# Bidirectional gated scan layers with normalisation, then a GELU feed-forward block

A Trainium2 kernel in raw Bass, and a series of changes to it. Each change is traced through the code, then its result is given.

Jobs of batch, direction and layer pass through a software pipeline whose loop is `for s in SLOTS`: the tensor engine makes gate products and transposes, the scalar engine applies sigmoid, tanh and normalisation, and the vector engine blends, scans and takes statistics. Each activation is held as a high part `AH` and a remainder `AL`, taken by the scalar and vector engines in turn from the same PSUM bank, or from `xbuf` for the inputs of batches 2 and up. Five PSUM banks form a ring; `BANK` numbers their users in a fixed order, and `claim(n)` makes the tensor engine wait before it reuses a bank. Tables such as `HIGHS`, `LOWS`, `RESID` and `T2N` turn the intended order of calls into semaphore counts, so a table that disagrees with the order in which its engine really increments can release a wait too early. After the scans, the feed-forward part runs with GELU on 32 units of 128 tokens.

## The inputs

The reference program's inputs, by name, type and shape:

~~~text
x: float32 [8, 512, 512]
ctx_1024: float32 [8, 512, 512]
cond_1024: float32 [8, 512]
L0_xcond_fusion_W: float32 [512, 1024]
L0_xcond_fusion_b: float32 [512]
L0_xcond_ln_gamma: float32 [512]
L0_xcond_ln_beta: float32 [512]
L0_ffn_W_fc: float32 [2048, 512]
L0_ffn_ln_w: float32 [2048]
L0_ffn_ln_b: float32 [2048]
L0_ffn_W_proj: float32 [512, 2048]
~~~

## The kernel

This version passes the check below. Parts that the changes do not touch are left out, as marked.

~~~python
from contextlib import ExitStack
import concourse.bass as bass
from concourse import mybir
F32 = mybir.dt.float32
F32R = mybir.dt.float32r
BF16 = mybir.dt.bfloat16
F16 = mybir.dt.float16
ALU = mybir.AluOpType
ACT = mybir.ActivationFunctionType
AX_X = mybir.AxisListType.X
RADD = bass.bass_isa.ReduceOp.add
NB = 8
S = 512
HID = 2048
L = 4
KC = 4
EPS = 1e-5
NU = 4 * NB
NC = HID // 128
NX1 = 9
LIFT = 2.0 ** 23
FALL_AT = (2, 3, 12)
LAST_ADDS = (0, 1, 2, 7)
LEFT = NB * NC - 2 - len(FALL_AT)
def behind(j):
    c = j - (NB - 1) * NC
    return None if j < 2 or c in FALL_AT else j - 2 - sum(f <= c for f in FALL_AT)
BUFFER = [j % 3 if j < (NB - 1) * NC else (j - (NB - 1) * NC + 3) % 8 for j in range(NB * NC)]
FORMER = [max([i for i in range(j) if BUFFER[i] == BUFFER[j]], default=None) for j in range(NB * NC)]
FUSE_AT = (2, 5, 8, 11)
JOBS = [
# ... lines 32 to 40 left out
NJ = len(JOBS)
JOB = {j: k for k, j in enumerate(JOBS)}
FIRST = [JOB[(b, 0, 0)] for b in range(NB)]
ORDER = [0, 1, None] + list(range(2, NJ))
SLOTS = range(6, len(ORDER) + 5)
TAILS = [(b, d, l) for b, dd, l in JOBS for d in ((0, 1) if l == 0 else (dd,))]
TAIL = {t: n for n, t in enumerate(TAILS)}
def place(t):
    return 2 * (t[0] % 2) + t[1]
def job(s):
    return ORDER[s] if 0 <= s < len(ORDER) else None
def tail(s):
    return None if job(s) is None or job(s) == NJ - 1 else TAIL[JOBS[job(s)]]
def tail_b(s):
    return TAIL[(JOBS[job(s)][0], 1, 0)] if job(s) is not None and JOBS[job(s)][2] == 0 else None
def batch(s):
    return JOBS[job(s)][0] if job(s) is not None and JOBS[job(s)][2] == 0 else None
def even(b):
    return b is not None and b % 2 == 0
def measured(s):
    if even(batch(s + 5)):
        return batch(s + 5)
    return batch(s + 3) + 1 if even(batch(s + 3)) else None
LAST = len(TAILS) - 1
RING_SLOT = [("B", "b", 3, 2), ("B", "f", 2, 0), ("B", "f", 2, 1), ("B", "b", 3, 3), ("B", "f", 2, 2), ("B", "f", 2, 3),
    ("B", "b", 3, 1), ("B", "b", 3, 0), ("T", "f", 1, 0), ("T", "b", 1, 0), ("T", "b", 2, 1), ("T", "f", 1, 1)]
NORM_SLOT = [("b", 4, 0), ("f", 4, 1), ("f", 3, 0), ("b", 4, 1)]
FEAT_SLOT = [("b", 5, 2), ("f", 4, 0), ("f", 4, 1), ("b", 5, 3), ("f", 4, 2), ("f", 4, 3), ("b", 5, 1), ("b", 5, 0)]
LOW_SLOT = [("f", 4, 0), ("f", 4, 1), ("b", 5, 3), ("f", 4, 2), ("f", 4, 3), ("b", 5, 1), ("b", 5, 0), ("b", 4, 2)]
STAT_SLOT = [("f", 3, 0), ("b", 3, 0), ("b", 4, 1), ("f", 3, 1)]
INV_SLOT = [("f", 4, 1), ("f", 3, 0), ("b", 4, 1), ("b", 3, 0)]
START_RING = [("x", 0, 0), ("x", 0, 1), ("x", 0, 2), ("x", 0, 3), ("V", 1), ("V", 2), ("x", 1, 2), ("x", 1, 0),
    ("x", 1, 1), ("x", 1, 3), ("V", 3), ("T", 0, 0), ("T", 0, 1), ("T", 1, 1), ("T", 1, 0), ("h", 0, 0), ("h", 0, 1),
    ("W", 1), ("W", 2), ("h", 0, 2), ("h", 0, 3), ("h", 1, 3), ("h", 1, 0), ("h", 1, 2), ("h", 1, 1), ("T", 3, 1),
    ("T", 2, 1), ("T", 2, 0), ("T", 3, 0), ("G", 0), ("W", 3), ("h", 2, 1), ("h", 2, 2), ("h", 2, 0), ("h", 2, 3),
    ("h", 3, 2), ("h", 3, 3), ("h", 3, 1), ("T", 4, 0), ("h", 3, 0), ("T", 4, 1), ("h", 4, 0), ("h", 4, 1),
    ("h", 4, 2), ("h", 4, 3), ("T", 5, 0), ("T", 5, 1)]
START_NORM = [("x", 0, 0), ("x", 1, 0), ("h", 0, 0), ("h", 0, 1), ("h", 1, 1), ("h", 1, 0), ("h", 3, 1), ("h", 2, 1),
    ("h", 2, 0), ("h", 3, 0)]
START_FEAT = [("x", 0, 0), ("x", 0, 2), ("x", 0, 1), ("x", 0, 3), ("x", 1, 0), ("x", 1, 1), ("x", 1, 2), ("x", 1, 3),
    ("h", 0, 1), ("h", 0, 0), ("h", 0, 2), ("h", 0, 3), ("h", 1, 0), ("h", 1, 3), ("h", 1, 2), ("h", 1, 1),
    ("h", 2, 2), ("h", 2, 0), ("h", 2, 1), ("h", 2, 3)]
START_LOW = [("x", 0, 0), ("x", 0, 1), ("x", 0, 2), ("x", 0, 3), ("x", 1, 0), ("x", 1, 1), ("x", 1, 2), ("x", 1, 3),
    ("h", 0, 0), ("h", 0, 1), ("h", 0, 2), ("h", 0, 3), ("h", 1, 0), ("h", 1, 2), ("h", 1, 3), ("h", 1, 1),
    ("h", 2, 0), ("h", 2, 1), ("h", 2, 2), ("h", 2, 3), ("h", 3, 2)]
START_STAT = [("h", 0, 0), ("h", 0, 1), ("h", 1, 1), ("h", 1, 0), ("h", 3, 1), ("h", 2, 1), ("h", 2, 0), ("h", 3, 0)]
START_INV = [("h", 0, 0), ("h", 0, 1), ("h", 1, 1), ("h", 1, 0), ("h", 3, 1), ("h", 2, 1), ("h", 2, 0), ("h", 3, 0)]
WEIGHT_D = [(0, 1), (0, 0), (1, 0), (2, 1), (3, 1), (3, 3), (3, 2)]
WEIGHT_P = [(0, 2), (0, 3), (1, 3), (2, 0), (1, 2), (1, 1), (2, 3), (3, 0), (2, 2)]
def subject(who, s):
    return tail(s) if who == "f" else tail_b(s) if who == "b" else batch(s)
def order(first, pattern):
    out = list(first)
# ... lines 94 to 97 left out
    return out
def layer(b):
    return -1 if b[0] == "x" else TAILS[b[1]][2]
SUM_SLOT = 23
ROW_SLOT = (4, 7)
USERS = []
# ... lines 104 to 118 left out
BANK = {u: n for n, u in enumerate(USERS)}
T1N = {u: n for n, u in enumerate(u for u in USERS if u[0] == "T")}
T2N = {u: n for n, u in enumerate(u for u in USERS if u[0] in "xh")}
NBACK = len(T2N)
NORMED = {u: n + 1 for n, u in enumerate(u for u in order(START_NORM, NORM_SLOT) if 0 <= layer(u) < 3)}
HIGHS = {u: n + 1 for n, u in enumerate(u for u in order(START_FEAT, FEAT_SLOT) if layer(u) < 3)}
RESID = {u: n + 1 for n, u in enumerate(u for u in order(START_FEAT, FEAT_SLOT) if 0 <= layer(u) < 3)}
LOWS = {u: n + 1 for n, u in enumerate(u for u in order(START_LOW, LOW_SLOT) if layer(u) < 3)}
STATS = {u: n + 1 for n, u in enumerate(order(START_STAT, STAT_SLOT) + [("h", LAST, 0), ("h", LAST, 1)])}
INVS = {u: n + 1 for n, u in enumerate(order(START_INV, INV_SLOT) + [("h", LAST, 0), ("h", LAST, 1)])}
SHIFTS = {u: n + 1 for n, u in enumerate(u for u in INVS if layer(u) < 3)}
NTOK = {}
# ... lines 131 to 133 left out
NTOK_OF = list(NTOK)
ADDS = [sum(4 * (JOBS[j][2] > 0) for j in range(k + 1)) for k in range(NJ)]
BY_ROW = (1, 2, 3)
NPREP = 40
PREP0 = 16
ABS0 = 6
MADE = [2 * n if n < 8 else n + 8 for n in range(NPREP)]
def pixart_block(nc, x, xt, wt, cond, fwt, fb, gamma, beta, fct, lnw, lnb, pjt, out):
    wfu = nc.dram_tensor("wfu_scratch", [2, 128, 8, 512], F32, kind="Internal").ap()
    wfc = nc.dram_tensor("wfc_scratch", [128, KC, 4, 512], F32, kind="Internal").ap()
    rows_hbm = nc.dram_tensor("rows_scratch", [3, 512], F32, kind="Internal").ap()
    sums_hbm = nc.dram_tensor("sums_scratch", [6, 512], F32, kind="Internal").ap()
    xrow_hbm = nc.dram_tensor("xrow_scratch", [NB, 2, 512], F32, kind="Internal").ap()
    wpj = nc.dram_tensor("wpj_scratch", [128, NC, 512], F32, kind="Internal").ap()
    hs = nc.dram_tensor("hs_scratch", [NB, 128, 2 * KC, S], F32, kind="Internal").ap()
    ctx, p0, p1, p2, p3, p4 = ExitStack(), ExitStack(), ExitStack(), ExitStack(), ExitStack(), ExitStack()
    def sb(stack, name, shape, dt=F32):
        return stack.enter_context(nc.sbuf_tensor(name, shape, dt))
    def sem(name):
        return ctx.enter_context(nc.semaphore(name))
# ... lines 154 to 179 left out
    RAW = []
# ... lines 181 to 188 left out
    WH, WL = [], []
# ... lines 190 to 192 left out
    AH, AL = {}, {}
# ... lines 194 to 196 left out
    H = [sb(p1, f"H{s}", [128, KC, S]) for s in range(4)]
# ... lines 198 to 225 left out
    FUH = sb(p2, "FUH", [128, 8, 512], F32R)
    FUL = sb(p2, "FUL", [128, 8, 512], F32R)
    FCA = sb(p2, "FCA", [128, 2, 4, 512], F32R)
    PJA = sb(p2, "PJA", [128, 8, 512], F32R)
    FCB = sb(p2, "FCB", [128, 2, 4, 512], F32R)
# ... lines 231 to 233 left out
    PJB = sb(p2, "PJB", [128, 8, 512], F32R)
# ... lines 235 to 247 left out
    c1 = sb(p2, "c1", [128, 512])
    x1 += [sb(p2, f"x1{i}", [128, 512]) for i in range(4, 8)] + [x18]
    gh += [xh[0][:, k, :] for k in range(4)] + [hch[0][:, 0:4, :].rearrange("p a t -> p (a t)")]
    gl += [glx[:, k, :] for k in range(4)] + [hcl[0][:, 0:4, :].rearrange("p a t -> p (a t)")]
    FC = [FCA[:, k, :, :].rearrange("p c n -> p (c n)") for k in range(2)]
    FC += [FCB[:, k, :, :].rearrange("p c n -> p (c n)") for k in range(2)]
    FC16 = [FC[k].bitcast(BF16)[:, 1::2] for k in range(4)]
    PJ = [PJA[:, k, :] for k in range(8)] + [PJB[:, k, :] for k in range(8)]
    p2.close()
    ps = ctx.enter_context(nc.psum_tensor("ps", [128, 8, 512], F32))
    PS = [ps[:, i, :] for i in range(8)]
    GATE = PS[0:3]
    RING_PS = [(7, 3, 4, 5, 6)[(i - BANK[("F", 3, 1)]) % 5] for i in range(5)]
    RING = [PS[i] for i in RING_PS]
    def two_banks(n):
        return ps[:, RING_PS[n % 5]:RING_PS[n % 5] + 2, :]
    TURNED, HIDDEN, PROJ = PS[0], (PS[1], PS[7]), PS[3:7]
    FUSED = {(u, h): RING[BANK[("F", u, h)] % 5] if u < 4 else PS[2] for u in range(NU) for h in range(2)}
    x_v = x.rearrange("b (i p) d -> b p i d", p=128)
    xt_v = xt.rearrange("b (k p) t -> b p k t", p=128)
    xrow_v = xrow_hbm.rearrange("b r (i p) -> b r p i", p=128)
    fct_v = fct.rearrange("(k p) (c n) -> p k c n", p=128, n=512)
    pjt_v = pjt.rearrange("(k p) n -> p k n", p=128)
    fwt_v = fwt.rearrange("(k p) n -> p k n", p=128)
    PIECES = [fct_v[:, k, c, :] for k in range(4) for c in range(4)] + [pjt_v[:, k, :] for k in range(16)]
    SOURCE = [fwt_v[:, k, :] for k in range(8)] + PIECES
    HOME = [wfu[i, :, k, :] for k in range(8) for i in range(2)]
    HOME += [wfc[:, k, c, :] for k in range(4) for c in range(4)] + [wpj[:, k, :] for k in range(16)]
    s_gp, s_fr = sem("s_gp"), sem("s_fr")
    s_bp, s_tot, s_mm, s_t1, s_t2 = sem("s_bp"), sem("s_tot"), sem("s_mm"), sem("s_t1"), sem("s_t2")
    f_fu, f_t1, f_fc, f_pj, f_st, f_cc = (
        sem(n) for n in ("f_fu", "f_t1", "f_fc", "f_pj", "f_st", "f_cc"))
# ... lines 280 to 319 left out
    def stored(t):
        return 16 * (t[0] // 2 + 1)
    @block.tensor
    def _(e):
        def claim(n):
# ... lines 325 to 341 left out
            else:
                e.wait_ge(s_al, LOWS[u])
        def shift(l):
            n = BANK[("W", l)]
# ... lines 346 to 358 left out
        def add_up():
            n = BANK[("M",)]
            claim(n)
            e.wait_ge(s_ss, 2)
            e.matmul(RING[n % 5][:, 0:2], ones[:].broadcast_to([128, 128]), ssum[:], start=True, stop=True).then_inc(s_tot, 1)
        def add_rows(h):
            n = BANK[("G", h)]
# ... lines 366 to 371 left out
        def mm(k, m):
            if k is None:
                return
            b, d, l = JOBS[k]
            s, i = place(JOBS[k]), 4 * k + m
            if i >= 3:
                e.wait_ge(s_sc, i - 2)
            n = 0
            for q in range(KC):
                if m == 0 and l == 0 and b >= 2:
                    e.wait_ge(s_xl, 2 * (b - 2) + 1 + q // 2)
                elif m == 0:
                    e.wait_ge(s_al, LOWS[("x", b, q) if l == 0 else ("h", TAIL[(b, d, l - 1)], q)])
                    if k == JOB[(0, 0, l)]:
                        if l == 0:
                            e.wait_ge(s_wa if q in (0, 3) else s_w0, (1, 1, 2, 2)[q])
                        else:
                            e.wait_ge(s_wh, 4 * l - 3 + q)
                        if (l, q) in WEIGHT_P:
                            e.wait_ge(s_wp, WEIGHT_P.index((l, q)) + 1)
                        else:
                            e.wait_ge(s_wd, WEIGHT_D.index((l, q)) + 1)
                for w, a in ((WH[l], AH[s]), (WL[l], AH[s]), (WH[l], AL[s])):
                    r = e.matmul(GATE[i % 3][:], w[:, q, m * 128:(m + 1) * 128], a[:, q, :], start=(n == 0), stop=(n == 11))
                    n += 1
            r.then_inc(s_mm, 1)
        def tokens(tau, pr):
            if tau is None:
                return
            t = TAILS[tau]
            s, k = place(t), JOB[(t[0], 0, 0)] if t[2] == 0 else JOB[t]
            if t[2] > 0:
                e.wait_ge(s_v, ADDS[k])
            elif t[1] == 0:
                e.wait_ge(s_sf, 4 * t[0] + 4)
            else:
                e.wait_ge(s_sc, 4 * k + 4)
            for i in range(2):
                n, c = BANK[("T", tau, pr, i)], (2 * pr + i) * 128
                claim(n)
                for m in range(KC):
                    r = e.transpose(RING[n % 5][:, m * 128:(m + 1) * 128], H[s][:, m, c:c + 128], ident[:])
                r.then_inc(s_t1, 1)
        def back(what, idx, m):
            if idx is None or layer((what, idx)) == 3:
                return
            n, w = BANK[(what, idx, m)], NTOK[(what, idx)] % 2
            if what == "h":
                e.wait_ge(s_nt, 2 * max(NORMED[("h", idx, 0)], NORMED[("h", idx, 1)]))
            else:
                e.wait_ge(s_xn, 4 * idx + 2)
            claim(n)
            for i in range(4):
                r = e.transpose(RING[n % 5][:, i * 128:(i + 1) * 128], ntok[w][:, i, m * 128:(m + 1) * 128], ident[:])
            r.then_inc(s_t2, 1)
        def unread(n):
            for i in range(n):
                e.transpose(GATE[2][:, 0:128], ident[:], ident[:])
        def first_back():
            for h in range(2):
# ... lines 432 to 434 left out
                for m in range(KC):
# ... lines 436 to 438 left out
                    if h == 1:
                        r.then_inc(s_t2, 1)
            unread(6)
        def fuse(u, h):
# ... lines 443 to 477 left out
        def fc_three_tiles():
            e.wait_ge(f_xh, 3)
            e.wait_ge(f_xl, 3)
            e.wait_ge(d_fc, 32)
            fc_of_first(slice(0, 384))
        def fc(j):
# ... lines 484 to 487 left out
            if j == 0:
                fc_of_first(slice(384, 512)).then_inc(f_fc, 1)
                return
            if j == 1:
# ... lines 492 to 588 left out
        back("h", 2, 2)
        back("h", 2, 0)
        mm(3, 0)
        back("h", 2, 3)
        mm(3, 1)
        back("h", 3, 2)
        back("h", 3, 3)
        mm(3, 2)
        back("h", 3, 1)
        tokens(4, 0)
        back("h", 3, 0)
        mm(3, 3)
        tokens(4, 1)
        mm(4, 0)
        mm(4, 1)
        back("h", 4, 0)
        back("h", 4, 1)
        back("h", 4, 2)
        back("h", 4, 3)
        mm(4, 2)
        tokens(5, 0)
        tokens(5, 1)
        mm(4, 3)
        for s in SLOTS:
            if s in ROW_SLOT:
                add_rows(ROW_SLOT.index(s))
            if s == SUM_SLOT:
                add_up()
            mm(job(s), 0)
            back("h", tail_b(s - 3), 2)
            mm(job(s), 1)
            back("h", tail(s - 2), 0)
            back("h", tail(s - 2), 1)
# ... lines 622 to 670 left out
    def _(e):
        def high_weights(k):
            e.wait_ge(d_w[0][k], 16)
            e.activation(WH[0][:, k, :], RAW[0][:, k, :], ACT.Copy).then_inc(s_wa, 1)
        def split(l, k):
            e.wait_ge(d_w[l][k], 16)
            if l == 1 and k == 0:
                e.wait_ge(d_c, 48)
            e.activation(WH[l][:, k, :], RAW[l][:, k, :], ACT.Copy, scale=gam[:, k:k + 1]).then_inc(s_wh, 1)
        def gates(k, m):
            if k is None:
                return
            b, d, l = JOBS[k]
            i = 4 * k + m
            c = i % 3
            bias = condt if l == 0 else cnd
            e.wait_ge(s_mm, i + 1)
            if i >= 5 and JOBS[(i - 5) // 4][2] == 0:
                e.wait_ge(s_sc, i - 5 + 1)
            if i >= 5 and JOBS[(i - 5) // 4][2] > 0:
                e.wait_ge(s_v, ADDS[(i - 5) // 4] - 3 + (i - 5) % 4)
            if i == 0:
                e.wait_ge(s_nc, 1)
            if m == 0 and l > 0 and k == JOB[(0, 0, l)]:
                e.wait_ge(s_cn, 2 * l)
            e.activation(yb[i % 5][:], GATE[c][:], ACT.Sigmoid, bias=ncnd[:, l, m:m + 1], scale=-1.0).then_inc(s_y, 1)
            e.activation(GATE[c][:], GATE[c][:], ACT.Tanh, bias=bias[:, l, m:m + 1]).then_inc(s_t, 1)
        def norm(tau, pr):
            if tau is None or layer(("h", tau)) == 3:
                return
            p, w = ("h", tau, pr), NTOK[("h", tau)]
            r = (STATS[p] - 1) % 8
            e.wait_ge(s_nb, SHIFTS[p])
            if w >= 2 and NORMED[p] < NORMED[("h", tau, 1 - pr)]:
                e.wait_ge(s_t2, max(T2N[(*NTOK_OF[w - 2], m)] for m in range(KC)) + 1)
            for i in range(2):
                e.activation(ntok[w % 2][:, 2 * pr + i, :], RING[BANK[("T", tau, pr, i)] % 5][:], ACT.Identity,
                             bias=nbp[:, r, i:i + 1], scale=rsp[:, r, i:i + 1]).then_inc(s_nt, 1)
        def norm_x(b):
            if b is None:
# ... lines 711 to 714 left out
            if w >= 2:
                e.wait_ge(s_t2, max(T2N[(*NTOK_OF[w - 2], m)] for m in range(KC)) + 1)
            for i in (0, 2) if b == 0 else range(4):
                if b == 0:
                    e.wait_ge(s_xb, i // 2 + 1)
                e.activation(ntok[w % 2][:, i, :], (xbuf1 if b == 1 else xbuf)[:, i, :], ACT.Identity, bias=nb[:, b % 2, i:i + 1],
                             scale=rs[:, b % 2, i:i + 1]).then_inc(s_xn, 1)
                if b == 0:
                    high_weights(3 * (i // 2))
        def feature(what, idx, m):
            if idx is None or layer((what, idx)) == 3:
                return
            u = (what, idx, m)
            n, s = BANK[u] % 5, 2 * (idx % 2) if what == "x" else place(TAILS[idx])
            e.wait_ge(s_t2, T2N[u] + 1)
            if what == "h":
                e.activation(H[s][:, m, :], RING[n][:], ACT.Identity, bias=bet[:, m:m + 1],
                             scale=gam[:, m:m + 1]).then_inc(s_h, 1)
            e.activation(AH[s][:, m, :], RING[n][:], ACT.Copy).then_inc(s_ah, 1)
        def high_x(b, h):
            if b is None:
                return
            s, p = 2 * (b % 2), slice(2 * h, 2 * h + 2)
            e.wait_ge(s_xk, 4 * (b - 2) + 2 * h + 2)
            if h == 0:
                e.wait_ge(s_mm, 4 * JOB[(b - 2, 0, 3)] + 4)
            e.activation(AH[s][:, p, :], xbuf[:, p, :], ACT.Copy).then_inc(s_xh, 1)
        def feature_pair(idx, p):
            if idx is None or layer(("h", idx)) == 3:
                return
            n, s = BANK[("h", idx, 2 * p)], place(TAILS[idx])
            for m in (2 * p, 2 * p + 1):
                e.wait_ge(s_t2, T2N[("h", idx, m)] + 1)
                e.activation(H[s][:, m, :], RING[BANK[("h", idx, m)] % 5][:], ACT.Identity, bias=bet[:, m:m + 1],
                             scale=gam[:, m:m + 1]).then_inc(s_h, 1)
            if RING_PS[n % 5] < 7:
                e.activation(AH[s][:, 2 * p:2 * p + 2, :], two_banks(n), ACT.Copy).then_inc(s_ah, 2)
                return
            for m in (2 * p, 2 * p + 1):
                e.activation(AH[s][:, m, :], RING[BANK[("h", idx, m)] % 5][:], ACT.Copy).then_inc(s_ah, 1)
        def absolute(n):
            e.wait_ge(d_ab[n % 2], 16 * (n // 2) + 16)
            e.activation(stg2[n % 2][:], stg2[n % 2][:], ACT.Abs, accum_out=asum[:, n:n + 1]).then_inc(s_abs, 1)
        def high(n):
            r = MADE[n]
            e.wait_ge(s_ct, n + 1)
            if n == 0:
                e.wait_ge(d_row, 16 * 3)
            if r >= 3:
                e.wait_ge(d_res[r % 3], 16 * (r // 3))
            e.activation(res[r % 3][:], raw[n % 2][:], ACT.Copy).then_inc(s_ph, 1)
        def take_row(l):
            e.wait_ge(s_fr, BY_ROW.index(l) + 1)
            e.activation(bw[l], RING[BANK[("V", l)] % 5][:], ACT.Copy).then_inc(s_rc, 1)
        def sign(n):
            r = MADE[n]
            e.wait_ge(s_pl, n + 1)
            e.wait_ge(d_res[r % 3], 16 * (r // 3))
            e.activation(res[r % 3][:], stg2[n % 2][:], ACT.Sign).then_inc(s_sg, 1)
        def made(s):
            if PREP0 < s <= PREP0 + 8:
                high(s - PREP0 - 1)
            if PREP0 + 8 < s <= PREP0 + NPREP:
                sign(s - PREP0 - 1)
        def sizes(s, i):
            if ABS0 <= s < ABS0 + 16:
                absolute(2 * (s - ABS0) + i)
        def whole(u):
# ... lines 783 to 786 left out
            if u == 0:
                e.wait_ge(s_mm, 4 * JOB[(7, 0, 3)] + 4)
            e.activation(hch[i][:], hc[i][:], ACT.Copy).then_inc(f_sh, 1)
        def unit_feat(u):
            b, t = u // 4, u % 4
# ... lines 792 to 798 left out
            e.activation(xh[b % 2][:, :, t * 128:(t + 1) * 128], TURNED[:].rearrange("p (a t) -> p a t", a=KC),
                         ACT.Copy, scale=LIFT).then_inc(f_xh, 1)
        def hidden(j):
            c = j % NC
            e.wait_ge(f_fc, j + 1)
            if j >= 2:
                e.wait_ge(f_s1, j - 1)
            e.activation(g[j % 2][:], HIDDEN[j % 2][:], ACT.Gelu, scale=1.0 / LIFT).then_inc(f_g, 1)
            e.wait_ge(f_g, j + 1)
            if FORMER[j] is not None:
# ... lines 809 to 813 left out
            if j == 0:
                e.wait_ge(d_col, 32)
            e.activation(gh[BUFFER[j]][:], g[j % 2][:], ACT.Copy, scale=wcol[:, c:c + 1]).then_inc(f_hi, 1)
            if j >= 1:
                e.wait_ge(f_s2, j)
            e.activation(sq[:], g[j % 2][:], ACT.Square).then_inc(f_sq, 1)
        def evacuate(u):
# ... lines 821 to 825 left out
            if u == 0:
                e.wait_ge(f_cbo, 4)
                e.wait_ge(d_cr, 16)
            e.activation(ob[t][:], PROJ[t][:], ACT.Copy, scale=rg[:, b % 2, t:t + 1]).then_inc(f_ev, 1)
        def mean_part(u):
            e.wait_ge(f_sm, NB)
            e.wait_ge(f_s1, NB * NC)
            e.wait_ge(f_lo, NB * NC)
            e.activation(g[u % 2][:], c1[:], ACT.Copy, scale=sg[:, (NB - 1) % 2, u % 4:u % 4 + 1]).then_inc(f_mp, 1)
        for i in (1, 3):
            e.dma_start(xbuf[:, i, :], x_v[0, :, i, :]).then_inc(d_x0[i], 16)
# ... lines 837 to 886 left out
        norm(2, 0)
        norm(3, 0)
        gates(2, 3)
        feature("h", 2, 2)
        feature("h", 2, 0)
        feature("h", 2, 1)
        feature("h", 2, 3)
        for s in SLOTS:
            sizes(s, 0)
            norm(tail_b(s - 4), 0)
            gates(job(s - 2), 0)
            feature("h", tail_b(s - 5), 2)
            norm(tail(s - 4), 1)
            gates(job(s - 2), 1)
            high_x(batch(s), 0)
            feature_pair(tail(s - 4), 0)
            feature("h", tail_b(s - 5), 3)
            feature_pair(tail(s - 4), 1)
            feature("h", tail_b(s - 5), 1)
            feature("h", tail_b(s - 5), 0)
            gates(job(s - 2), 2)
            if s == 57:
                whole(0)
            sizes(s, 1)
            made(s)
            norm(tail(s - 3), 0)
            gates(job(s - 2), 3)
            high_x(batch(s), 1)
            norm(tail_b(s - 4), 1)
        whole(1)
        whole(2)
        whole(3)
        unit_feat(0)
# ... lines 920 to 936 left out
    def _(e):
        def blend(k, m):
            if k is None:
                return
            i = 4 * k + m
            c = i % 3
            e.wait_ge(s_t, i + 1)
            e.scalar_tensor_tensor(GATE[c][:], yb[i % 5][:], 1.0, GATE[c][:], ALU.subtract, ALU.mult, reverse0=True).then_inc(s_p, 1)
        def scan(k, m):
            if k is None:
                return
            b, d, l = JOBS[k]
            i = 4 * k + m
            c = i % 3
            e.wait_ge(s_a, i + 1)
            e.wait_ge(s_p, i + 1)
            if l > 0:
                rv = slice(None, None, -1) if d else slice(None)
                e.tensor_tensor_scan(yb[i % 5][:, rv], ab[c][:, rv], GATE[c][:, rv], 0.0, ALU.mult, ALU.add).then_inc(s_sc, 1)
                return
            s = 2 * (b % 2)
            if b >= 2 and m == 0:
                e.wait_ge(d_hs[s], stored((b - 2, 0, 3)))
                e.wait_ge(d_hs[s + 1], stored((b - 2, 1, 3)))
                e.wait_ge(s_t1, max(T1N[("T", TAIL[(b - 2, i, 3)], p, 1)] for i in (0, 1) for p in (0, 1)) + 1)
            e.tensor_tensor_scan(H[s][:, m, :], ab[c][:], GATE[c][:], 0.0, ALU.mult, ALU.add).then_inc(s_sf, 1)
            e.tensor_tensor_scan(H[s + 1][:, m, :][:, ::-1], ab[c][:, ::-1], GATE[c][:, ::-1], 0.0, ALU.mult,
                                 ALU.add).then_inc(s_sc, 1)
        def stats(tau, pr):
            if tau is None:
                return
            n = STATS[("h", tau, pr)] - 1
            r = n % 8
            for i in range(2):
                u = ("T", tau, pr, i)
                e.wait_ge(s_t1, T1N[u] + 1)
                e.bn_stats(bnp[:, r, i, 0:6], RING[BANK[u] % 5][:]).then_inc(s_bs, 1)
            for i in range(2):
                e.wait_ge(s_bs, 2 * n + i + 1)
                e.bn_aggr(mvp[:, r, i, :], bnp[:, r, i, :]).then_inc(s_ag, 1)
        def low(what, idx, m):
            if idx is None or layer((what, idx)) == 3:
                return
            u = (what, idx, m)
            s = 2 * (idx % 2) if what == "x" else place(TAILS[idx])
            e.wait_ge(s_ah, HIGHS[u])
            e.tensor_tensor(AL[s][:, m, :], RING[BANK[u] % 5][:], AH[s][:, m, :].bitcast(F32), ALU.subtract).then_inc(s_al, 1)
        def low_x(b, h):
            if b is None:
                return
            s, p = 2 * (b % 2), slice(2 * h, 2 * h + 2)
            e.wait_ge(s_xh, 2 * (b - 2) + h + 1)
            e.tensor_tensor(AL[s][:, p, :], xbuf[:, p, :], AH[s][:, p, :].bitcast(F32), ALU.subtract).then_inc(s_xl, 1)
        def low_pair(idx, p):
            if idx is None or layer(("h", idx)) == 3:
                return
            n, s, m = BANK[("h", idx, 2 * p)], place(TAILS[idx]), slice(2 * p, 2 * p + 2)
            if RING_PS[n % 5] == 7:
                low("h", idx, 2 * p)
                low("h", idx, 2 * p + 1)
                return
            e.wait_ge(s_ah, HIGHS[("h", idx, 2 * p + 1)])
            e.tensor_tensor(AL[s][:, m, :], two_banks(n), AH[s][:, m, :].bitcast(F32), ALU.subtract).then_inc(s_al, 2)
        def first_rows(i):
            e.wait_ge(s_xb, i // 2 + 1)
            e.tensor_scalar(ntok[0][:, i, :], xbuf[:, i, :], rs[:, 0, i:i + 1], nb[:, 0, i:i + 1], ALU.mult,
                            ALU.add).then_inc(s_xv, 1)
        def input_stats(b):
            if b is None:
                return
            r = b % 2
            if b == 0:
                e.wait_ge(s_c, 4)
                for h in range(2):
                    for i in (2 * h, 2 * h + 1):
                        e.wait_ge(d_x0[i], 16)
                        e.bn_stats(bn[:, 0, i, 0:6], xbuf[:, i, :]).then_inc(s_xs, 1)
                    for i in (2 * h, 2 * h + 1):
# ... lines 1015 to 1029 left out
        def high_weights(k):
            e.wait_ge(d_w[0][k], 16)
            e.tensor_copy(WH[0][:, k, :], RAW[0][:, k, :]).then_inc(s_w0, 1)
        def low_weights(l, k):
# ... lines 1034 to 1037 left out
            if l == 0:
                e.tensor_tensor(WL[0][:, k, :], RAW[0][:, k, :], WH[0][:, k, :].bitcast(F32), ALU.subtract).then_inc(s_wd, 1)
                return
            e.wait_ge(s_fr, BY_ROW.index(l) + 1)
            e.scalar_tensor_tensor(WL[l][:, k, :], RAW[l][:, k, :], gam[:, k:k + 1], WH[l][:, k, :].bitcast(F32), ALU.mult,
                                   ALU.subtract).then_inc(s_wd, 1)
        def biases(l):
            e.wait_ge(s_bp, l)
            e.tensor_tensor(cnd[:, l, :], RING[BANK[("W", l)] % 5][:, 0:KC], condt[:, l, :], ALU.add).then_inc(s_cn, 1)
            e.scalar_tensor_tensor(ncnd[:, l, :], RING[BANK[("W", l)] % 5][:, 0:KC], -1.0, condt[:, l, :], ALU.mult,
                                   ALU.subtract).then_inc(s_cn, 1)
        def centred(s):
            if PREP0 <= s < PREP0 + 8:
                center(s - PREP0)
        def sums_abs():
            for w in range(2):
                e.wait_ge(s_abs, 32)
                e.reduce_sum(ssum[:, w:w + 1], asum[:, 16 * w:16 * w + 16], axis=AX_X).then_inc(s_ss, 1)
# ... lines 1056 to 1071 left out
        def center(n):
            e.wait_ge(d_raw[n % 2], 16 * (n // 2) + 16)
            e.wait_ge(d_fb, 32 if n < 4 else 48)
            e.scalar_tensor_tensor(raw[n % 2][:], raw[n % 2][:], gam[:, n % KC:n % KC + 1], fbb[:], ALU.mult,
                                   ALU.subtract).then_inc(s_ct, 1)
        def thresholds():
            e.wait_ge(s_tot, 1)
            e.tensor_scalar(th[:], RING[BANK[("M",)] % 5][:, 0:2], 1.0 / (512 * HID), 1e-6, ALU.mult, ALU.add).then_inc(s_ss, 1)
            e.wait_ge(s_ss, 3)
            e.tensor_scalar(nth[:], th[:], -0.5, None, ALU.mult).then_inc(s_th, 1)
            e.wait_ge(s_th, 1)
            e.tensor_scalar(th[:], th[:], 0.5, None, ALU.mult).then_inc(s_th, 1)
        def cut(u):
            i = u % 2
            e.wait_ge(f_sh, u + 1)
            e.tensor_tensor(hcl[i][:], hc[i][:], hch[i][:].bitcast(F32), ALU.subtract).then_inc(f_sp, 1)
        def resid(u, h):
            b, t, i, r = u // 4, u % 4, u % NX1, u % 2
# ... lines 1090 to 1112 left out
        def unit_norm(u):
            r = u % 2
            e.wait_ge(f_r1, u + 1)
            if u >= 1:
                e.wait_ge(f_t1, u)
            e.tensor_scalar(n1[:], x1[u % NX1][:], mv[:, r, 0, 0:1], rs[:, r, 0:1], ALU.subtract, ALU.mult).then_inc(f_n1, 1)
        def unit_lo(u):
            b, t = u // 4, u % 4
# ... lines 1121 to 1126 left out
            e.scalar_tensor_tensor(xl16[b % 2][:, :, sl], TURNED[:].rearrange("p (a t) -> p a t", a=KC), LIFT,
                                   xh[b % 2][:, :, sl].bitcast(F32), ALU.mult, ALU.subtract).then_inc(f_xl, 1)
        def low_part(j):
            c = j % NC
# ... lines 1131 to 1135 left out
            e.scalar_tensor_tensor(gl[BUFFER[j]][:], g[j % 2][:], wcol[:, c:c + 1], gh[BUFFER[j]][:].bitcast(F32), ALU.mult,
                                   ALU.subtract).then_inc(f_lo, 1)
        def total(j):
            b, c = j // NC, j % NC
# ... lines 1140 to 1160 left out
        def columns():
# ... lines 1162 to 1164 left out
            e.wait_ge(f_bw, 1)
            e.tensor_tensor(wrest[:], wbcol[:], piece[0], ALU.subtract).then_inc(f_bl, 1)
            e.wait_ge(f_bl, 1)
            e.tensor_copy(piece[1], wrest[:]).then_inc(f_bw, 1)
            e.wait_ge(f_bw, 2)
            e.tensor_tensor(wrest[:], wrest[:], piece[1], ALU.subtract).then_inc(f_bl, 1)
            e.wait_ge(f_bl, 2)
            e.tensor_copy(piece[2], wrest[:]).then_inc(f_bw, 1)
        def sum_rows():
            e.wait_ge(f_cc, 2)
            e.tensor_copy(ob[3][0:102, :], PS[2][0:102, :]).then_inc(f_cs, 1)
        def sum_part(q):
            if q == 1:
                e.wait_ge(f_cs, 1)
            else:
                e.wait_ge(f_cp, q - 1)
            e.tensor_tensor(ob[2][0:6, :], ob[3][32 * q:32 * q + 6, :], ob[3 if q == 1 else 2][0:6, :], ALU.add).then_inc(f_cp, 1)
        def deviation(b):
# ... lines 1183 to 1196 left out
            e.wait_ge(f_ms, b + 1)
            e.tensor_tensor(vge[:, r, :], veg[:, r, :], msq[:, r, :], ALU.subtract).then_inc(f_v2, 1)
        def shifted(u):
            b, t = u // 4, u % 4
            e.wait_ge(f_sm, b + 1)
            e.wait_ge(f_xc, u + 1)
            e.scalar_tensor_tensor(x1[u % NX1][:], c1[:], sg[:, b % 2, t:t + 1], x1[u % NX1][:], ALU.mult,
                                   ALU.add).then_inc(f_xb, 1)
# ... lines 1205 to 1263 left out
        biases(3)
        bias_rows(0)
        blend(2, 3)
        low_weights(3, 3)
        low("h", 2, 0)
        low("h", 2, 1)
        scan(2, 3)
        low("h", 2, 2)
        blend(3, 0)
        low("h", 2, 3)
        scan(3, 0)
        low_weights(3, 2)
        blend(3, 1)
        low("h", 3, 2)
        for s in SLOTS:
            low_x(batch(s - 1), 1)
            scan(job(s - 2), 1)
            low_pair(tail(s - 4), 0)
            low("h", tail_b(s - 5), 3)
            low_pair(tail(s - 4), 1)
            stats(tail(s - 3), 0)
            low("h", tail_b(s - 5), 1)
            stats(tail_b(s - 3), 0)
            low("h", tail_b(s - 5), 0)
            stats(tail_b(s - 4), 1)
            blend(job(s - 2), 2)
            stats(tail(s - 3), 1)
            scan(job(s - 2), 2)
            input_stats(measured(s))
            low_x(batch(s), 0)
            if s == ABS0 + 16:
                sums_abs()
            if s == 57:
                cut(0)
            if s == 58:
                cut(1)
            blend(job(s - 2), 3)
            centred(s)
# ... lines 1302 to 1371 left out
    def _(e):
        def minus():
            e.wait_ge(d_c, 48)
            e.wait_ge(s_b32, 1)
            e.tensor_copy(bet32[:, :, 0], bet[:]).then_inc(s_b32, 1)
            e.tensor_scalar(ncnd[:, 0, :], condt[:, 0, :], -1.0, 1.0, ALU.mult, ALU.mult).then_inc(s_nc, 1)
        def keep(k, m):
# ... lines 1379 to 1384 left out
        def add(k, m):
# ... lines 1386 to 1389 left out
            e.wait_ge(s_sc, i + 1)
            e.wait_ge(s_h, RESID[("h", TAIL[(b, d, l - 1)], m)])
            e.tensor_tensor(H[s][:, m, :], H[s][:, m, :], yb[i % 5][:], ALU.add).then_inc(s_v, 1)
        def inv(tau, pr):
# ... lines 1394 to 1407 left out
        def low_weights(l, k):
# ... lines 1409 to 1414 left out
            if l > 0:
                e.wait_ge(s_fr, BY_ROW.index(l) + 1)
                e.tensor_scalar(RAW[l][:, k, :], RAW[l][:, k, :], gam[:, k:k + 1], None, ALU.mult).then_inc(s_ws, 1)
                e.wait_ge(s_ws, sum(w[0] > 0 for w in WEIGHT_P[:WEIGHT_P.index((l, k)) + 1]))
            e.tensor_tensor(WL[l][:, k, :], RAW[l][:, k, :], WH[l][:, k, :].bitcast(F32), ALU.subtract).then_inc(s_wp, 1)
        def columns_of_rows():
            e.wait_ge(d_c, 48)
            e.wait_ge(s_gb, 1)
            e.tensor_scalar(gb[:, :, 0], gam[:], 1.0 / 512, None, ALU.mult).then_inc(s_gb, 1)
            e.tensor_copy(gb[:, :, 1], bet[:]).then_inc(s_gb, 1)
        def inv_x(b):
            if b is None:
# ... lines 1427 to 1447 left out
        def center_x(b, q):
            if b is None:
                return
            if q == 0:
                e.wait_ge(d_xt, 16 * (b - 1))
                e.wait_ge(d_rm, 32 * (b - 1))
            e.tensor_tensor(xbuf[:, q, :], xbuf[:, q, :], xrow[:, 0, :], ALU.subtract).then_inc(s_xc, 1)
        def scale_x(b, q):
            if b is None:
                return
            e.wait_ge(s_xc, 4 * (b - 2) + q + 1)
            e.tensor_tensor(xbuf[:, q, :], xbuf[:, q, :], xrow[:, 1, :], ALU.mult).then_inc(s_xk, 1)
        def excess(n):
# ... lines 1461 to 1468 left out
            e.wait_ge(s_pp, n - 7)
            e.tensor_tensor(stg2[n % 2][:], raw[n % 2][:], stg2[n % 2][:], ALU.subtract).then_inc(s_pl, 1)
        def rest(n):
            r = MADE[n]
            e.wait_ge(s_ph, n + 1)
            if r >= 2:
                e.wait_ge(d_res[(r + 1) % 3], 16 * ((r + 1) // 3))
            e.tensor_tensor(res[(r + 1) % 3][:], raw[n % 2][:], res[r % 3][:].bitcast(F32), ALU.subtract).then_inc(s_pl, 1)
        def remains(s):
            if PREP0 < s <= PREP0 + 8:
                rest(s - PREP0 - 1)
        def pieces(s):
            if PREP0 + 8 <= s < PREP0 + NPREP:
                excess(s - PREP0)
        def addx(u):
            i = u % 3
            e.wait_ge(d_xr[i], 16 * (u // 3) + 16)
            if u == 0:
                e.wait_ge(d_fb, 64)
            e.tensor_tensor(xr[i][:], xr[i][:], fbb[:], ALU.add).then_inc(f_xf, 1)
        def inv_1(u):
            r = u % 2
            e.wait_ge(f_a1, u + 1)
            e.tensor_tensor(rs[:, r, 0:1], mv[:, r, 0:1, 1], nhalf[:, 0:1], ALU.pow).then_inc(f_r1, 1)
# ... lines 1493 to 1501 left out
        def whole_row(i):
            e.wait_ge(d_cc, 96)
            for k in (i, 2 + i):
                e.tensor_tensor((c1, cB)[i][:], (c1, cB)[i][:], ob[k][:], ALU.add).then_inc(f_cbo, 1)
                e.wait_ge(f_cbo, 2 * i + 1 + k // 2)
        def add_c(u):
            e.wait_ge(f_n1, u + 1)
            if u == 0:
                e.wait_ge(f_cbo, 4)
            e.tensor_tensor(x1[u % NX1][:], x1[u % NX1][:], cB[:], ALU.add).then_inc(f_xc, 1)
        def add_mean(u):
            e.wait_ge(f_mp, u - NU + 3)
            e.wait_ge(f_xc, u + 1)
            e.tensor_tensor(x1[u % NX1][:], x1[u % NX1][:], g[u % 2][:], ALU.add).then_inc(f_ma, 1)
        def final(u):
            e.wait_ge(f_ev, u + 1)
            e.wait_ge(f_xb, u + 1)
            e.tensor_tensor(ob[u % 4][:], ob[u % 4][:], x1[u % NX1][:], ALU.add).then_inc(f_fin, 1)
# ... lines 1520 to 1621 left out
    def _(e):
        def load_w(l):
            v = wt[l].rearrange("(k p) n -> p k n", p=128)
            for k in range(KC):
                e.dma_start(RAW[l][:, k, :], v[:, k, :]).then_inc(d_w[l][k], 16)
# ... lines 1627 to 1635 left out
        def put_moments(b):
            e.wait_ge(s_xr, b + 2)
            e.dma_start(xrow_v[b, 0], mvx[:, b % 2, :, 0], allow_slow_non_contiguous=True).then_inc(d_xo, 16)
            e.dma_start(xrow_v[b, 1], rs[:, b % 2, :], allow_slow_non_contiguous=True).then_inc(d_xo, 16)
# ... lines 1640 to 1653 left out
        def store(t):
            b, d, l = t
            s = place(t)
            e.wait_ge(s_v, ADDS[JOB[t]])
            e.dma_start(hs[b, :, KC * d:KC * d + KC, :], H[s][:]).then_inc(d_hs[s], 16)
        def load_half(h):
            if h == 0:
                e.wait_ge(s_xn, 6)
            else:
                e.wait_ge(s_gp, 1)
            e.dma_start(xbuf1[:], fwt_v[:, KC * h:KC * h + KC, :]).then_inc(d_rw, 16)
        def put_rows():
            e.wait_ge(s_gs, 8)
            e.dma_start(rows_hbm[0:1, :], raw0[0:1, :]).then_inc(d_row, 16)
            e.dma_start(rows_hbm[1:2, :], xbuf1[0:1, 0, :]).then_inc(d_row, 16)
            e.wait_ge(s_gv, 2)
            e.dma_start(rows_hbm[2:3, :], fbb[1:2, :]).then_inc(d_row, 16)
        def spread_row(i):
            if i == 0:
                e.wait_ge(d_row, 48)
            else:
                e.wait_ge(s_ct, 4 * i)
            e.dma_start(fbb[:], rows_hbm[i].partition_broadcast(128)).then_inc(d_fb, 16)
        def load_raw(n):
            if n == 0:
                e.wait_ge(d_row, 48)
            if n >= 2:
                e.wait_ge(s_pl, n - 1)
            e.dma_start(raw[n % 2][:], SOURCE[n]).then_inc(d_raw[n % 2], 16)
# ... lines 1683 to 1722 left out
        e.dma_start(condt[:], cond).then_inc(d_c, 16)
        e.dma_start(gam[:], gamma).then_inc(d_c, 16)
        e.dma_start(bet[:], beta).then_inc(d_c, 16)
        load_w(0)
        load_w(1)
# ... lines 1728 to 1808 left out
def kernel(**inputs):
# ... lines 1810 to 1831 left out
    for name, v in data.items():
        v = _np.ascontiguousarray(v)
        arrays[f"in_{name}"] = v
        args.append(nc.dram_tensor(f"in_{name}", v.shape, _mybir.dt.from_np(v.dtype), kind="ExternalInput").ap())
    o = nc.dram_tensor("out_0", (NB, S, 512), _mybir.dt.float32, kind="ExternalOutput").ap()
# ... lines 1837 to 1840 left out
~~~

## The check

Each version is built for the chip and then run in the instruction-level simulator with its race detector on. The run must end, and the outputs must be finite and agree with the reference within bounds. A version can fail by a data race (a PSUM bank conflict among them), a semaphore race, a deadlock, NaN or inf, wrong values, a read of memory that it has not written, or a refusal by the build. The simulator fills memory that was never written with NaN and refuses most reads of bytes that still belong to an earlier tile.

## Change 1, to the kernel above

~~~diff
--- before.py
+++ after.py
@@ -66,15 +66,15 @@
     ("B", "b", 3, 1), ("B", "b", 3, 0), ("T", "f", 1, 0), ("T", "b", 1, 0), ("T", "b", 2, 1), ("T", "f", 1, 1)]
 NORM_SLOT = [("b", 4, 0), ("f", 4, 1), ("f", 3, 0), ("b", 4, 1)]
 FEAT_SLOT = [("b", 5, 2), ("f", 4, 0), ("f", 4, 1), ("b", 5, 3), ("f", 4, 2), ("f", 4, 3), ("b", 5, 1), ("b", 5, 0)]
-LOW_SLOT = [("f", 4, 0), ("f", 4, 1), ("b", 5, 3), ("f", 4, 2), ("f", 4, 3), ("b", 5, 1), ("b", 5, 0), ("b", 4, 2)]
+LOW_SLOT = [("f", 4, 0), ("f", 4, 1), ("b", 5, 3), ("b", 5, 1), ("f", 4, 2), ("f", 4, 3), ("b", 5, 0), ("b", 4, 2)]
 STAT_SLOT = [("f", 3, 0), ("b", 3, 0), ("b", 4, 1), ("f", 3, 1)]
 INV_SLOT = [("f", 4, 1), ("f", 3, 0), ("b", 4, 1), ("b", 3, 0)]
 START_RING = [("x", 0, 0), ("x", 0, 1), ("x", 0, 2), ("x", 0, 3), ("V", 1), ("V", 2), ("x", 1, 2), ("x", 1, 0),
     ("x", 1, 1), ("x", 1, 3), ("V", 3), ("T", 0, 0), ("T", 0, 1), ("T", 1, 1), ("T", 1, 0), ("h", 0, 0), ("h", 0, 1),
     ("W", 1), ("W", 2), ("h", 0, 2), ("h", 0, 3), ("h", 1, 3), ("h", 1, 0), ("h", 1, 2), ("h", 1, 1), ("T", 3, 1),
     ("T", 2, 1), ("T", 2, 0), ("T", 3, 0), ("G", 0), ("W", 3), ("h", 2, 1), ("h", 2, 2), ("h", 2, 0), ("h", 2, 3),
-    ("h", 3, 2), ("h", 3, 3), ("h", 3, 1), ("T", 4, 0), ("h", 3, 0), ("T", 4, 1), ("h", 4, 0), ("h", 4, 1),
-    ("h", 4, 2), ("h", 4, 3), ("T", 5, 0), ("T", 5, 1)]
+    ("h", 3, 2), ("h", 3, 3), ("h", 3, 1), ("T", 4, 0), ("h", 3, 0), ("T", 4, 1), ("h", 4, 2), ("h", 4, 0),
+    ("h", 4, 1), ("h", 4, 3), ("T", 5, 0), ("T", 5, 1)]
 START_NORM = [("x", 0, 0), ("x", 1, 0), ("h", 0, 0), ("h", 0, 1), ("h", 1, 1), ("h", 1, 0), ("h", 3, 1), ("h", 2, 1),
     ("h", 2, 0), ("h", 3, 0)]
 START_FEAT = [("x", 0, 0), ("x", 0, 2), ("x", 0, 1), ("x", 0, 3), ("x", 1, 0), ("x", 1, 1), ("x", 1, 2), ("x", 1, 3),
@@ -260,7 +260,8 @@
     RING_PS = [(7, 3, 4, 5, 6)[(i - BANK[("F", 3, 1)]) % 5] for i in range(5)]
     RING = [PS[i] for i in RING_PS]
     def two_banks(n):
-        return ps[:, RING_PS[n % 5]:RING_PS[n % 5] + 2, :]
+        i = RING_PS[n % 5]
+        return ps[:, 7:2:-4, :] if i == 7 else ps[:, i:i + 2, :]
     TURNED, HIDDEN, PROJ = PS[0], (PS[1], PS[7]), PS[3:7]
     FUSED = {(u, h): RING[BANK[("F", u, h)] % 5] if u < 4 else PS[2] for u in range(NU) for h in range(2)}
     x_v = x.rearrange("b (i p) d -> b p i d", p=128)
@@ -601,9 +602,9 @@
         tokens(4, 1)
         mm(4, 0)
         mm(4, 1)
+        back("h", 4, 2)
         back("h", 4, 0)
         back("h", 4, 1)
-        back("h", 4, 2)
         back("h", 4, 3)
         mm(4, 2)
         tokens(5, 0)
@@ -747,11 +748,7 @@
                 e.wait_ge(s_t2, T2N[("h", idx, m)] + 1)
                 e.activation(H[s][:, m, :], RING[BANK[("h", idx, m)] % 5][:], ACT.Identity, bias=bet[:, m:m + 1],
                              scale=gam[:, m:m + 1]).then_inc(s_h, 1)
-            if RING_PS[n % 5] < 7:
-                e.activation(AH[s][:, 2 * p:2 * p + 2, :], two_banks(n), ACT.Copy).then_inc(s_ah, 2)
-                return
-            for m in (2 * p, 2 * p + 1):
-                e.activation(AH[s][:, m, :], RING[BANK[("h", idx, m)] % 5][:], ACT.Copy).then_inc(s_ah, 1)
+            e.activation(AH[s][:, 2 * p:2 * p + 2, :], two_banks(n), ACT.Copy).then_inc(s_ah, 2)
         def absolute(n):
             e.wait_ge(d_ab[n % 2], 16 * (n // 2) + 16)
             e.activation(stg2[n % 2][:], stg2[n % 2][:], ACT.Abs, accum_out=asum[:, n:n + 1]).then_inc(s_abs, 1)
@@ -990,13 +987,10 @@
         def low_pair(idx, p):
             if idx is None or layer(("h", idx)) == 3:
                 return
-            n, s, m = BANK[("h", idx, 2 * p)], place(TAILS[idx]), slice(2 * p, 2 * p + 2)
-            if RING_PS[n % 5] == 7:
-                low("h", idx, 2 * p)
-                low("h", idx, 2 * p + 1)
-                return
+            s, m = place(TAILS[idx]), slice(2 * p, 2 * p + 2)
             e.wait_ge(s_ah, HIGHS[("h", idx, 2 * p + 1)])
-            e.tensor_tensor(AL[s][:, m, :], two_banks(n), AH[s][:, m, :].bitcast(F32), ALU.subtract).then_inc(s_al, 2)
+            e.tensor_tensor(AL[s][:, m, :], two_banks(BANK[("h", idx, 2 * p)]), AH[s][:, m, :].bitcast(F32),
+                            ALU.subtract).then_inc(s_al, 2)
         def first_rows(i):
             e.wait_ge(s_xb, i // 2 + 1)
             e.tensor_scalar(ntok[0][:, i, :], xbuf[:, i, :], rs[:, 0, i:i + 1], nb[:, 0, i:i + 1], ALU.mult,
@@ -1280,9 +1274,9 @@
             scan(job(s - 2), 1)
             low_pair(tail(s - 4), 0)
             low("h", tail_b(s - 5), 3)
-            low_pair(tail(s - 4), 1)
             stats(tail(s - 3), 0)
             low("h", tail_b(s - 5), 1)
+            low_pair(tail(s - 4), 1)
             stats(tail_b(s - 3), 0)
             low("h", tail_b(s - 5), 0)
             stats(tail_b(s - 4), 1)
~~~

The change issues ("h", 4, 2) first in START_RING and on the tensor engine, moves low_pair(tail(s - 4), 1) and its LOW_SLOT entries behind chunk 1 of tail_b(s - 5), and has two_banks serve every pair. Two things are to be checked: whether 7:2:-4 yields bank 7 then bank 3, and whether two_banks(BANK[("h", 4, 2)]) covers the banks of ("h", 4, 2) and ("h", 4, 3).

With `i == 7`, `ps[:, 7:2:-4, :]` takes index 7, then 3; the next, -1, is outside. `RING_PS` is a rotation of `(7, 3, 4, 5, 6)`, where 3 follows 7. So `two_banks(n)` is always the bank of n and the bank of n + 1.

`START_RING` now lists `("h", 4, 2)`, `("h", 4, 0)`, `("h", 4, 1)`, `("h", 4, 3)`. If the first is n, then n + 1 is chunk 0 and chunk 3 is n + 3. Tail 4 is `tail(s - 4)` at s = 7. There `feature_pair` for chunks 0 and 1 lifts `s_ah` from 24 to 26, which is `HIGHS[("h", 4, 1)]`, and releases `low_pair`, which reads their banks.

`tail_b(2)` is None, so the scalar engine goes on to chunks 2 and 3, and its Copy through `two_banks` reads chunk 0's bank. No wait separates that from the vector engine's read of the same bank, a collision that the Trainium skill's page "PSUM — Partial Sum Buffer" counts even for two reads. The Copy also fills `AH` chunk 3 with chunk 0's values, but outputs are compared only after the run.

Verdict: it fails with a data race.

Result: the version failed with a data race.

~~~text
PsumBankConflict: PSUM bank conflict (core 0): DVE READ(ps) and the earlier Activation READ(ps) both use PSUM bank 6, partitions 0-31, and nothing orders them: the earlier instruction is Activation instruction #130 and engine DVE is only synchronized with Activation instructions through #127. Two engines may not access one 2048-byte PSUM bank within the same 32-partition quadrant at the same time, reads included and whether or not their bytes overlap (here partitions 0-127 on Activation and 0-127 on DVE): the bank is one single-ported RAM per partition and the hardware does not arbitrate. On trn2 the NEFF runs to completion and NRT reports TRAINIUM_NC_ERROR_TYPE_PSUM_COLLISION (NRT_EXEC_COMPLETED_WITH_ERR, code 1004), a colliding read can return corrupted data and a colliding Activation or DVE write is mostly dropped; measured for every pairing of a PE write, an Activation read or write and a DVE read or write in one block, clean across quadrants and across banks. Order the two with a semaphore wait, or put them on different banks. (neuron-cc's scheduler fences such pairs, in a pass concourse does not run; Tile serializes the accesses to each PSUM bank.)
[cut]
~~~

## Change 2, to the kernel above

~~~diff
--- before.py
+++ after.py
@@ -66,7 +66,7 @@
     ("B", "b", 3, 1), ("B", "b", 3, 0), ("T", "f", 1, 0), ("T", "b", 1, 0), ("T", "b", 2, 1), ("T", "f", 1, 1)]
 NORM_SLOT = [("b", 4, 0), ("f", 4, 1), ("f", 3, 0), ("b", 4, 1)]
 FEAT_SLOT = [("b", 5, 2), ("f", 4, 0), ("f", 4, 1), ("b", 5, 3), ("f", 4, 2), ("f", 4, 3), ("b", 5, 1), ("b", 5, 0)]
-LOW_SLOT = [("f", 4, 0), ("f", 4, 1), ("b", 5, 3), ("f", 4, 2), ("f", 4, 3), ("b", 5, 1), ("b", 5, 0), ("b", 4, 2)]
+LOW_SLOT = [("f", 4, 0), ("f", 4, 1), ("b", 5, 3), ("b", 5, 1), ("f", 4, 2), ("f", 4, 3), ("b", 5, 0), ("b", 4, 2)]
 STAT_SLOT = [("f", 3, 0), ("b", 3, 0), ("b", 4, 1), ("f", 3, 1)]
 INV_SLOT = [("f", 4, 1), ("f", 3, 0), ("b", 4, 1), ("b", 3, 0)]
 START_RING = [("x", 0, 0), ("x", 0, 1), ("x", 0, 2), ("x", 0, 3), ("V", 1), ("V", 2), ("x", 1, 2), ("x", 1, 0),
@@ -601,9 +601,9 @@
         tokens(4, 1)
         mm(4, 0)
         mm(4, 1)
+        back("h", 4, 2)
         back("h", 4, 0)
         back("h", 4, 1)
-        back("h", 4, 2)
         back("h", 4, 3)
         mm(4, 2)
         tokens(5, 0)
@@ -1280,9 +1280,9 @@
             scan(job(s - 2), 1)
             low_pair(tail(s - 4), 0)
             low("h", tail_b(s - 5), 3)
-            low_pair(tail(s - 4), 1)
             stats(tail(s - 3), 0)
             low("h", tail_b(s - 5), 1)
+            low_pair(tail(s - 4), 1)
             stats(tail_b(s - 3), 0)
             low("h", tail_b(s - 5), 0)
             stats(tail_b(s - 4), 1)
~~~

The change issues back("h", 4, 2) before back("h", 4, 0), and moves low_pair(tail(s - 4), 1) and its LOW_SLOT entries behind chunk 1 of tail_b(s - 5), leaving START_RING as it is. Two things are to be checked: whether the tensor engine's s_t2 increments for tail 4 come in the order that T2N counts, and whether LOW_SLOT lists the chunks in the vector engine's s_al order.

`T2N` counts the x and h entries in `START_RING` order. Eight x entries and sixteen h entries of tails 0 to 3 come first, so `("h", 4, 0)` is 24 and `("h", 4, 2)` is 26. At s = 7 the scalar engine's `feature_pair` for chunk 0 waits for `s_t2` at `T2N[("h", idx, m)] + 1`, which is 25. The tensor engine now runs `back("h", 4, 2)` first, and matmuls complete in program order (the Trainium skill, "TensorE: Matmul & The Clock Gate"). The 25th increment is therefore chunk 2's.

The scalar engine is then free to read `RING[BANK[("h", idx, m)] % 5]` for chunk 0 while the four transposes of `back("h", 4, 0)` are still writing that bank. `claim(n)` holds the tensor engine only, and `gates(job(s - 2), 1)`, ahead on the scalar queue, awaits `mm(4, 1)`, which precedes all these backs. A write and a read meet on one PSUM bank.

In `LOW_SLOT` the order is chunks 0 and 1, then 3 and 1 of `tail_b`, then 2 and 3, then 0 of `tail_b`. The printed vector calls follow it, and the last entry, `("b", 4, 2)`, is not moved, so that table agrees.

Verdict: it fails with a data race.

Result: the version failed with a data race.

~~~text
PsumBankConflict: PSUM bank conflict (core 0): Activation READ(ps) and the earlier PE WRITE(ps) both use PSUM bank 5, partitions 0-31, and nothing orders them: the earlier instruction is PE instruction #466 and engine Activation is only synchronized with PE instructions through #462. Two engines may not access one 2048-byte PSUM bank within the same 32-partition quadrant at the same time, reads included and whether or not their bytes overlap (here partitions 0-127 on PE and 0-127 on Activation): the bank is one single-ported RAM per partition and the hardware does not arbitrate. On trn2 the NEFF runs to completion and NRT reports TRAINIUM_NC_ERROR_TYPE_PSUM_COLLISION (NRT_EXEC_COMPLETED_WITH_ERR, code 1004), a colliding read can return corrupted data and a colliding Activation or DVE write is mostly dropped; measured for every pairing of a PE write, an Activation read or write and a DVE read or write in one block, clean across quadrants and across banks. Order the two with a semaphore wait, or put them on different banks. (neuron-cc's scheduler fences such pairs, in a pass concourse does not run; Tile serializes the accesses to each PSUM bank.)
[cut]
~~~

## Change 3, to the kernel above

~~~diff
--- before.py
+++ after.py
@@ -739,19 +739,6 @@
             if h == 0:
                 e.wait_ge(s_mm, 4 * JOB[(b - 2, 0, 3)] + 4)
             e.activation(AH[s][:, p, :], xbuf[:, p, :], ACT.Copy).then_inc(s_xh, 1)
-        def feature_pair(idx, p):
-            if idx is None or layer(("h", idx)) == 3:
-                return
-            n, s = BANK[("h", idx, 2 * p)], place(TAILS[idx])
-            for m in (2 * p, 2 * p + 1):
-                e.wait_ge(s_t2, T2N[("h", idx, m)] + 1)
-                e.activation(H[s][:, m, :], RING[BANK[("h", idx, m)] % 5][:], ACT.Identity, bias=bet[:, m:m + 1],
-                             scale=gam[:, m:m + 1]).then_inc(s_h, 1)
-            if RING_PS[n % 5] < 7:
-                e.activation(AH[s][:, 2 * p:2 * p + 2, :], two_banks(n), ACT.Copy).then_inc(s_ah, 2)
-                return
-            for m in (2 * p, 2 * p + 1):
-                e.activation(AH[s][:, m, :], RING[BANK[("h", idx, m)] % 5][:], ACT.Copy).then_inc(s_ah, 1)
         def absolute(n):
             e.wait_ge(d_ab[n % 2], 16 * (n // 2) + 16)
             e.activation(stg2[n % 2][:], stg2[n % 2][:], ACT.Abs, accum_out=asum[:, n:n + 1]).then_inc(s_abs, 1)
@@ -899,9 +886,11 @@
             norm(tail(s - 4), 1)
             gates(job(s - 2), 1)
             high_x(batch(s), 0)
-            feature_pair(tail(s - 4), 0)
+            feature("h", tail(s - 4), 2)
+            feature("h", tail(s - 4), 0)
+            feature("h", tail(s - 4), 1)
             feature("h", tail_b(s - 5), 3)
-            feature_pair(tail(s - 4), 1)
+            feature("h", tail(s - 4), 3)
             feature("h", tail_b(s - 5), 1)
             feature("h", tail_b(s - 5), 0)
             gates(job(s - 2), 2)
~~~

The change removes feature_pair and calls feature once per chunk of tail(s - 4), in the order 2, 0, 1, 3, with FEAT_SLOT as before. Two things are to be checked: whether the HIGHS count that low_pair awaits on s_ah is reached only after both its AH chunks are written, and whether the RESID count that add awaits on s_h is reached only after its H chunk is written.

`START_FEAT` has 20 entries and slot 6 adds tail 3's four, so `FEAT_SLOT` gives tail 4's chunks 0, 1, 2, 3 the `s_ah` counts 25 to 28. At s = 7 `tail_b(2)` is None, and the calls run 2, 0, 1, 3, each with `.then_inc(s_ah, 1)`. Count 26, `HIGHS[("h", 4, 1)]`, comes once chunks 2 and 0 are copied.

`low_pair` for chunks 0 and 1 awaits no more than 26, then reads chunk 1's bank and `AH` chunk 1. `feature` for chunk 1 is the next scalar call, and its Copy reads that same bank to write that same `AH` chunk. Nothing orders the two engines: they collide on the bank, and the remainder may be taken from an `AH` chunk not yet written.

On `s_h`, `RESID` gives chunk 0 the count 17, which chunk 2's Identity now brings. That count alone no longer covers chunk 0. However, `add` also has `e.wait_ge(s_sc, i + 1)`, and its job's `mm` awaits the four `LOWS` of the tail. The collision at `low_pair` comes ahead of all that.

Verdict: it fails with a data race.

Result: the version failed with a data race.

~~~text
PsumBankConflict: PSUM bank conflict (core 0): DVE READ(ps) and the earlier Activation READ(ps) both use PSUM bank 6, partitions 0-31, and nothing orders them: the earlier instruction is Activation instruction #130 and engine DVE is only synchronized with Activation instructions through #128. Two engines may not access one 2048-byte PSUM bank within the same 32-partition quadrant at the same time, reads included and whether or not their bytes overlap (here partitions 0-127 on Activation and 0-127 on DVE): the bank is one single-ported RAM per partition and the hardware does not arbitrate. On trn2 the NEFF runs to completion and NRT reports TRAINIUM_NC_ERROR_TYPE_PSUM_COLLISION (NRT_EXEC_COMPLETED_WITH_ERR, code 1004), a colliding read can return corrupted data and a colliding Activation or DVE write is mostly dropped; measured for every pairing of a PE write, an Activation read or write and a DVE read or write in one block, clean across quadrants and across banks. Order the two with a semaphore wait, or put them on different banks. (neuron-cc's scheduler fences such pairs, in a pass concourse does not run; Tile serializes the accesses to each PSUM bank.)
[cut]
~~~

## Change 4, to the kernel above

~~~diff
--- before.py
+++ after.py
@@ -66,7 +66,7 @@
     ("B", "b", 3, 1), ("B", "b", 3, 0), ("T", "f", 1, 0), ("T", "b", 1, 0), ("T", "b", 2, 1), ("T", "f", 1, 1)]
 NORM_SLOT = [("b", 4, 0), ("f", 4, 1), ("f", 3, 0), ("b", 4, 1)]
 FEAT_SLOT = [("b", 5, 2), ("f", 4, 0), ("f", 4, 1), ("b", 5, 3), ("f", 4, 2), ("f", 4, 3), ("b", 5, 1), ("b", 5, 0)]
-LOW_SLOT = [("f", 4, 0), ("f", 4, 1), ("b", 5, 3), ("f", 4, 2), ("f", 4, 3), ("b", 5, 1), ("b", 5, 0), ("b", 4, 2)]
+LOW_SLOT = [("f", 4, 0), ("f", 4, 1), ("b", 5, 3), ("b", 5, 1), ("f", 4, 2), ("f", 4, 3), ("b", 5, 0), ("b", 4, 2)]
 STAT_SLOT = [("f", 3, 0), ("b", 3, 0), ("b", 4, 1), ("f", 3, 1)]
 INV_SLOT = [("f", 4, 1), ("f", 3, 0), ("b", 4, 1), ("b", 3, 0)]
 START_RING = [("x", 0, 0), ("x", 0, 1), ("x", 0, 2), ("x", 0, 3), ("V", 1), ("V", 2), ("x", 1, 2), ("x", 1, 0),
~~~

The change moves ("b", 5, 1) ahead of ("f", 4, 2) and ("f", 4, 3) in LOW_SLOT and leaves the vector engine's order of calls alone. Two things are to be checked: whether each tensor-engine step relying on the lowered LOWS count runs only after low has read that chunk's bank and written AL, and whether s_al reaches the two raised counts without later work from the waiting tensor engine.

Take a slot where `tail(s - 4)` and `tail_b(s - 5)` both have chunks, with `s_al` at c; otherwise the counts are unchanged. `LOW_SLOT` now gives `tail_b` chunk 1 c + 4, `tail` chunks 2 and 3 c + 5 and c + 6, `tail_b` chunk 0 c + 7. The calls bring c + 5 with the second `low_pair`, c + 6 with chunk 1, c + 7 with chunk 0. `mm` takes q = 0 first, so it awaits c + 7 before reading `AL` chunk 1. `("B", "f", 2, 3)` stands directly before `("B", "b", 3, 1)` in `RING_SLOT`, so c + 6 is awaited for the former's bank before the latter's is claimed.

Count c + 5 comes from the pair itself. Count c + 6 also needs `stats(tail(s - 3), 0)` and chunk 1. The claim awaiting it stands five ring numbers on, behind `("B", "b", 3, 1)` and both banks of `("T", "f", 1, 0)`, which feed those two. It is i = 0 of a `tokens` call whose i = 1 already awaited c + 6. The four transposes between feed `stats` calls behind chunk 1's `low`. The tail's next `mm` comes at least a slot later, since `mm(job(s), 0)` stands ahead of a slot's `back` calls.

Verdict: it passes the check.

Result: the version passed the check.
